# A change to a kernel

A Trainium2 kernel in raw Bass. Each change is traced through the code before it is run; then its result is given, and at the end why.

## The inputs

From the reference program:

~~~python
kernel_name = 'mk_prb_d1_jaxref_r8_bfec6f'
_drawn_inputs = setup_inputs
def setup_inputs(seed: int=0):
    np.random.seed(seed)
    _w = jnp.asarray
    def _L0_attn_setup():
        import jax, jax.numpy as jnp
        import numpy as np
        HEAD_NUM = 16
        NEG_BIG = 1000000.0
        key = jax.random.key(seed)
        ks = jax.random.split(key, 5)
        E = 128
        B, S = (1, 512)
        x = jax.random.normal(ks[0], (B, S, E), dtype=jnp.float32)
        W1 = jax.random.normal(ks[1], (E, 3 * E), dtype=jnp.float32) * (1.0 / np.sqrt(E))
        b1 = jax.random.normal(ks[2], (3 * E,), dtype=jnp.float32) * 0.02
        Wp = jax.random.normal(ks[3], (E, E), dtype=jnp.float32) * (1.0 / np.sqrt(E))
        bp = jax.random.normal(ks[4], (E,), dtype=jnp.float32) * 0.02
        return {'x': x, 'W1': W1, 'b1': b1, 'Wp': Wp, 'bp': bp}
    _L0_attn_in = _L0_attn_setup()
    def _L0_ffn_setup():
        import jax, jax.numpy as jnp
        import numpy as np
        TOP_K = 2
        def _ffn(x, gw, uw, dw):
            return jax.nn.silu(x @ gw.T) * (x @ uw.T) @ dw.T
        key = jax.random.key(seed)
        ks = jax.random.split(key, 8)
        w = lambda k, shape: jax.random.normal(k, shape, jnp.float32) * 0.02
        return dict(x=jax.random.normal(ks[0], (4, 256, 128), jnp.float32), gate_w=w(ks[1], (8, 128)), expert_gate=w(ks[2], (8, 352, 128)), expert_up=w(ks[3], (8, 352, 128)), expert_down=w(ks[4], (8, 128, 352)), shared_gate=w(ks[5], (352, 128)), shared_up=w(ks[6], (352, 128)), shared_down=w(ks[7], (128, 352)))
    _L0_ffn_in = _L0_ffn_setup()
    _d = {'L0_attn_x': _L0_attn_in['x'], 'L0_attn_W1': _L0_attn_in['W1'], 'L0_attn_b1': _L0_attn_in['b1'], 'L0_attn_Wp': _L0_attn_in['Wp'], 'L0_attn_bp': _L0_attn_in['bp'], 'L0_ffn_gate_w': _L0_ffn_in['gate_w'], 'L0_ffn_expert_gate': _L0_ffn_in['expert_gate'], 'L0_ffn_expert_up': _L0_ffn_in['expert_up'], 'L0_ffn_expert_down': _L0_ffn_in['expert_down'], 'L0_ffn_shared_gate': _L0_ffn_in['shared_gate'], 'L0_ffn_shared_up': _L0_ffn_in['shared_up'], 'L0_ffn_shared_down': _L0_ffn_in['shared_down']}
    _x0 = _d['L0_attn_x']
    _d['L0_attn_x'] = jax.random.normal(jax.random.fold_in(jax.random.key(seed), 1), (8, 512, 128), dtype=_x0.dtype)
    del _x0
    return _d
def setup_inputs(seed=0):
    import zlib
    import numpy as np
    out = dict(_drawn_inputs(seed))
    spreads = {}
    factors = {'L0_attn_b1': 17.328,
     'L0_attn_bp': 15.961,
     'L0_ffn_gate_w': 8.0,
     'L0_ffn_expert_gate': 8.0,
     'L0_ffn_expert_up': 8.0,
     'L0_ffn_expert_down': 8.0,
     'L0_ffn_shared_gate': 5.959,
     'L0_ffn_shared_up': 5.908,
     'L0_ffn_shared_down': 5.937}
    for name, (base, spread) in spreads.items():
        noise = np.random.default_rng([zlib.crc32(name.encode()), seed]).standard_normal(out[name].shape)
        drawn = base * np.exp(spread * noise) if base else spread * noise
        out[name] = jnp.asarray(drawn.astype(out[name].dtype))
    for name, factor in factors.items():
        out[name] = (out[name] * factor).astype(out[name].dtype)
    return out
~~~

## The kernel

This version passes the check below. Parts that the changes do not touch are left out, as marked.

~~~python
from contextlib import ExitStack
import concourse.bass as bass
from concourse import mybir
F32 = mybir.dt.float32
F32R = mybir.dt.float32r
BF16 = mybir.dt.bfloat16
I32 = mybir.dt.int32
U32 = mybir.dt.uint32
ALU = mybir.AluOpType
ACT = mybir.ActivationFunctionType
AX = mybir.AxisListType
P = 128
E = 128
B, S = 8, 512
T = B * S
H = 16
D = E // H
NB = S // P
NT = T // P
HG = 4
NG = H // HG
NX = 8
F = 352
FC = 3
FR = F - 2 * P
NTILE = 2 * T // P + NX
SLOTS = NTILE * P
NPAIR = NTILE // 2
PR = 2 * P
SCALE = float(D) ** -0.5
EPS = 1e-5
NEG = -1.0e30
NU = 11
ST_KB = [0, 0, 0, 0, 1, 1, 1, 1, 2, 2, 3]
ST_HEADS = [[0], [1], [2], [3], [0], [1], [2], [3], [0, 1], [2, 3], [0, 1, 2, 3]]
MX_QB = [0, 1, 1, 2, 2, 2, 2, 3, 3, 3, 3]
MX_HEADS = [[0, 1, 2, 3], [0, 1], [2, 3], [0], [1], [2], [3], [0], [1], [2], [3]]
UB = NG * NU
AHEAD = NU + 6
AV_UNITS = [4, 8, 10, 11]
PRIME_AO, PRIME_T, PRIME_F, PRIME_ATOUT = 2, 2, 1, 1
def attention_moe_kernel(nc, x, w_qkv, b_qkv, w_out, b_out, gate_w, e_gu, e_down, s_gu, s_down, out):
    x_tok = x.rearrange("b s e -> (b s) e")
    out_tok = out.rearrange("b s e -> (b s) e")
    q_rows = nc.dram_tensor("q_rows", [H, 3 * D, S], F32, kind="Internal").ap()
    k_rows = nc.dram_tensor("k_rows", [H, 3 * D, S], F32, kind="Internal").ap()
    sorted_x = nc.dram_tensor("sorted_x", [SLOTS, E], F32, kind="Internal").ap()
    sorted_y = nc.dram_tensor("sorted_y", [SLOTS, E], F32, kind="Internal").ap()
    att_T = nc.dram_tensor("att_T", [B, E, S], F32, kind="Internal").ap()
    with ExitStack() as ctx:
        def sb(name, shape, dt=F32, stack=ctx):
            return stack.enter_context(nc.sbuf_tensor(name, shape, dt))
        def ps(name, shape, stack=ctx):
            return stack.enter_context(nc.psum_tensor(name, shape, F32))
        def sem(name):
            return ctx.enter_context(nc.semaphore(name))
# ... lines 57 to 59 left out
        before = sb("before", [P, P], BF16)
# ... lines 61 to 84 left out
        attn = ExitStack()
        q_bd, k_st = [], []
        for i in range(2):
            q_bd.append(sb(f"q_bd{i}", [P, H, S], F32R, attn))
            k_st.append(sb(f"k_st{i}", [P, NG, S], F32R, attn))
        v32 = [sb(f"v32_{i}", [P, NB, H, 32], F32, attn) for i in range(2)]
        q_hi = sb("q_hi", [P, S], F32R, attn)
# ... lines 92 to 99 left out
        m_row = [sb(f"m_row{g}", [HG * NB, P], F32R, attn) for g in range(NG)]
        one_row = sb("one_row", [1, S], F32, attn)
        inv_sum = sb("inv_sum", [P, NB * HG], F32, attn)
        logit = sb("logit", [P, NT, NX], F32, attn)
# ... lines 104 to 106 left out
        hot_bf = sb("hot_bf", [P, NT + 1, NX], BF16, attn)
        rank = sb("rank", [P, NT + 1, NX], F32, attn)
        four = sb("four", [P, NT, NX // 2], F32, attn)
        two = sb("two", [P, NT, NX // 4], F32, attn)
# ... lines 111 to 114 left out
        rows_i = sb("rows_i", [P, NX], I32, attn)
        rows_f = sb("rows_f", [P, NX], F32, attn)
        end_row = sb("end_row", [P, NX], F32, attn)
        base_row = sb("base_row", [P, NX], F32, attn)
        past = sb("past", [1, NTILE, NX], F32, attn)
        tile_f = sb("tile_f", [1, NTILE], F32, attn)
        first = ExitStack()
        x_all = sb("x_all", [P, NT, E], F32, first)
        first.close()
        probs = sb("probs", [P, NU, S], F32, attn)
        attn.close()
        ffn = ExitStack()
        egu = sb("egu", [P, NX, 2, F], F32, ffn)
        edn = sb("edn", [P, NX, FC, E], F32, ffn)
        sb("rest_of_batch_buffers", [P, (H + NG) * S - NX * (2 * F + FC * E)], F32, ffn)
        xg = [sb(f"xg{i}", [P, 2, E], F32, ffn) for i in range(2)]
        xgT = [sb(f"xgT{i}", [P, 2, P], F32, ffn) for i in range(2)]
        sg = sb("sg", [P, 2, F], F32, ffn)
        hid = sb("hid", [P, 2, F], F32, ffn)
        hidT = [sb(f"hidT{i}", [P, FC, 2, P], F32, ffn) for i in range(2)]
        y_sb = [sb(f"y_sb{i}", [P, 2, E], F32, ffn) for i in range(2)]
        s_sig = sb("s_sig", [P, FC, S], F32, ffn)
        s_hid = [sb(f"s_hid{i}", [P, FC, S], F32, ffn) for i in range(2)]
        a_in = [sb(f"a_in{i}", [P, S], F32, ffn) for i in range(2)]
        x_in = [sb(f"x_in{i}", [P, NB, E], F32, ffn) for i in range(2)]
        resT = sb("resT", [P, S], F32, ffn)
        picked = [sb(f"picked{i}", [P, 2, NB, E], F32, ffn) for i in range(2)]
        o_sb = [sb(f"o_sb{i}", [P, NB, E], F32, ffn) for i in range(2)]
        ffn.close()
        bank = [ps(f"bank{i}", [P, S]) for i in range(8)]
        st_bank, mx_bank, av_bank = bank[0:2], bank[2:4], bank[4:6]
        row_bank, proj_bank = bank[6], bank[7]
        x_ld = [sem(f"x_ld{i}") for i in range(4)]
        w_early, w_late, egu_ld = sem("w_early"), sem("w_late"), sem("egu_ld")
        consts, cleared, ones_set = sem("consts"), sem("cleared"), sem("ones_set")
        fill_done = sem("fill_done")
        stats, std_done = sem("stats"), sem("std_done")
        vec_p, stat1, o_half = sem("vec_p"), sem("stat1"), sem("o_half")
        xn_done, xT_done, xnT_done = sem("xn_done"), sem("xT_done"), sem("xnT_done")
        lg_done, lg_kept = sem("lg_done"), sem("lg_kept")
        vec = sem("vec")
        z_ready, e_ready, hot_ready, count_done, counts_kept, base_ready, routed = (
            sem(n) for n in ("z_ready", "e_ready", "hot_ready", "count_done", "counts_kept", "base_ready", "routed"))
        scattered, columns_set, vec_r = sem("scattered"), sem("columns_set"), sem("vec_r")
        qk_proj, qk_hi, qk_split = sem("qk_proj"), sem("qk_hi"), sem("qk_split")
        q_wr, k_wr = sem("q_wr"), sem("k_wr")
        qk_ld = [sem(f"qk_ld{i}") for i in range(2)]
        v_proj, v_biased, v_tr, v_ready = sem("v_proj"), sem("v_biased"), sem("v_tr"), sem("v_ready")
        mx_done, red_done, m_tr, m_ready = sem("mx_done"), sem("red_done"), sem("m_tr"), sem("m_ready")
        m_ld = [sem(f"m_ld{g}") for g in range(NG)]
        st_done, exp_done, masked, av_done, av_out, t_done = (sem(n) for n in ("st_done", "exp_done", "masked", "av_done", "av_out", "t_done"))
        inv_done, a_done, f_done, aT_ready, aT_st = (sem(n) for n in ("inv_done", "a_done", "f_done", "aT_ready", "aT_st"))
        xg_ld = [sem(f"xg_ld{i}") for i in range(2)]
        y_st = [sem(f"y_st{i}") for i in range(2)]
        xg_tr, xgT_done, gu_done, sg_done, hid_done, hid_tr, hidT_done, y_done, y_out = (
            sem(n) for n in ("xg_tr", "xgT_done", "gu_done", "sg_done", "hid_done", "hid_tr", "hidT_done", "y_done", "y_out"))
        sgu_done, ssig_done, shid_done, res_done, res_out, o_tr, o_base, o_sum = (
            sem(n) for n in ("sgu_done", "ssig_done", "shid_done", "res_done", "res_out", "o_tr", "o_base", "o_sum"))
        s_ld = [sem(f"s_ld{i}") for i in range(2)]
        got = [sem(f"got{i}") for i in range(2)]
        o_st = [sem(f"o_st{i}") for i in range(2)]
        block = ctx.enter_context(nc.Block())
        def half(b, par, n):
            if isinstance(b, int):
                return (b + n) // 2
            return b[1] + (par + n) // 2
        def at(b, par):
            return b if isinstance(b, int) else 2 * b[1] + par
        def shift(t, par, d):
            if isinstance(t, int):
                return t + d, (t + d) % 2
            return ("r", t[1] + (par + d) // 2), (par + d) % 2
        def loads_of(t):
            return t.rearrange("(g j) r t -> j r g t", j=HG)
        @block.sync
        def _(sp):
            for i in range(4):
                n = T // 4
                sp.dma_start(x_all[:, i * NT // 4:(i + 1) * NT // 4, :],
                             x_tok[i * n:(i + 1) * n, :].rearrange("(n p) e -> p n e", p=P)).then_inc(x_ld[i], 16)
                if i == 0:
                    sp.dma_start(gate[:], gate_w).then_inc(w_early, 16)
                    sp.dma_start(wqkv[:], w_qkv).then_inc(w_early, 16)
                    sp.dma_start(bqkv[:], b_qkv).then_inc(w_early, 16)
            def constant_rows(par):
                for g in range(NG):
                    sp.dma_start(k_st[par][P - 1:P, g, :].bitcast(F32), one_row[:]).then_inc(w_late, 16)
            sp.wait_ge(ones_set, 1)
            sp.wait_ge(cleared, 1)
            constant_rows(0)
            def split_rows_out(b, par):
                n = at(b, par)
                for c, (hi, lo, rows, done) in enumerate(((q_hi, q_lo, q_rows, q_wr), (k_hi, k_lo, k_rows, k_wr))):
                    sp.wait_ge(qk_split, sp.snap(2 * n + c + 1))
                    order = (hi, hi, lo) if c == 0 else (hi, lo, hi)
                    for r in range(3):
                        sp.dma_start(rows[:, r * D:(r + 1) * D, :], order[r][:].bitcast(F32)).then_inc(done, 16)
            def split_rows_in(b, par):
                n = at(b, par)
                sp.wait_ge(q_wr, sp.snap(48 * (n + 1)))
                sp.wait_ge(k_wr, sp.snap(48 * (n + 1)))
                for j in range(HG):
                    strip = slice(32 * j, 32 * j + 3 * D)
                    sp.dma_start(q_bd[par][strip, j:H:HG, :].bitcast(F32), loads_of(q_rows)[j]).then_inc(qk_ld[par], 16)
                    sp.dma_start(k_st[par][strip, :, :].bitcast(F32), loads_of(k_rows)[j]).then_inc(qk_ld[par], 16)
            def max_row_in(b, par, g):
                n = at(b, par)
                sp.wait_ge(m_ready, sp.snap(NG * n + g + 1))
                sp.dma_start(q_bd[par][P - 1:P, HG * g:HG * (g + 1), :].bitcast(F32), m_row[g][:].bitcast(F32)).then_inc(m_ld[g], 16)
            split_rows_out(0, 0)
            sp.wait_ge(cleared, 2)
            split_rows_in(0, 0)
            half_rows = SLOTS // P // 2 * E
            sp.wait_ge(cleared, 3)
            for i in range(2):
                sp.dma_start(sorted_x.rearrange("(p k) e -> p (k e)", p=P)[:, i * half_rows:(i + 1) * half_rows],
                             q_bd[1][:, 0:half_rows // S, :].bitcast(F32).rearrange("p h s -> p (h s)")).then_inc(fill_done, 16)
            sp.wait_ge(qk_ld[0], 16 * 2 * HG)
            max_row_in(0, 0, 0)
            split_rows_out(1, 1)
            sp.wait_ge(fill_done, 32)
            split_rows_in(1, 1)
            for g in range(1, NG - 1):
                max_row_in(0, 0, g)
            constant_rows(1)
            sp.dma_start(wout[:], w_out).then_inc(w_late, 16)
            sp.dma_start(bout[:], b_out).then_inc(w_late, 16)
            sp.dma_start(sgu[:], s_gu).then_inc(w_late, 16)
            sp.dma_start(sdn[:, 0:2, :], s_down[0:2 * P, :].rearrange("(c f) e -> f c e", f=P)).then_inc(w_late, 16)
            sp.dma_start(sdn[0:FR, 2, :], s_down[2 * P:F, :]).then_inc(w_late, 16)
            def attention(b, par, more, more2):
                n = at(b, par)
                nxt, _ = shift(b, par, 1)
                nxt2, _ = shift(b, par, 2)
                max_row_in(b, par, NG - 1)
                if more:
                    max_row_in(nxt, 1 - par, 0)
                if more2:
                    sp.wait_ge(qk_ld[1 - par], sp.snap(16 * 2 * HG * (half(b, par, 1) + 1)))
                    split_rows_out(nxt2, par)
                if more:
                    max_row_in(nxt, 1 - par, 1)
                if more2:
                    sp.wait_ge(st_done, sp.snap(UB * (n + 1)))
                    split_rows_in(nxt2, par)
                if more:
                    max_row_in(nxt, 1 - par, 2)
                dst = sp.snap(n * E) if not isinstance(n, int) else n * E
                sp.wait_ge(aT_ready, sp.snap(n + 1 + PRIME_ATOUT))
                sp.dma_start(att_T.rearrange("b e s -> (b e) s")[bass.ds(dst, E), :], a_T[:]).then_inc(aT_st, 16)
            with sp.Fori(0, B // 2 - 1) as i:
                for par in range(2):
                    attention(("r", i), par, True, True)
            attention(B - 2, 0, True, False)
            sp.wait_ge(st_done, UB * (B - 1))
            sp.dma_start(egu[:], e_gu).then_inc(egu_ld, 16)
            for c in range(2):
                sp.dma_start(edn[:, :, c, :], e_down[:, c * P:(c + 1) * P, :].rearrange("x f e -> f x e")).then_inc(egu_ld, 16)
# ... lines 273 to 277 left out
            def pair_rows(t, n):
                start = sp.snap(n * PR) if not isinstance(n, int) else n * PR
                return t[bass.ds(start, PR), :].rearrange("(k p) e -> p k e", p=P)
            for t in range(2):
                sp.dma_start(xg[t][:], pair_rows(sorted_x, t)).then_inc(xg_ld[t], 16)
            def expert_pair(t, par, load, store):
                n = at(t, par)
                if load:
                    sp.wait_ge(xg_tr, sp.snap(n + 1))
                    sp.dma_start(xg[par][:], pair_rows(sorted_x, n + 2)).then_inc(xg_ld[par], 16)
                if store:
                    sp.wait_ge(y_out, sp.snap(n - 1))
                    sp.dma_start(pair_rows(sorted_y, n - 2), y_sb[par][:]).then_inc(y_st[par], 16)
# ... lines 291 to 297 left out
            def last_in(b, par):
                n = at(b, par)
                src = n * E if isinstance(n, int) else sp.snap(n * E)
                tok = n * S if isinstance(n, int) else sp.snap(n * S)
                sp.dma_start(a_in[par][:], att_T.rearrange("b e s -> (b e) s")[bass.ds(src, E), :]).then_inc(s_ld[par], 16)
                sp.dma_start(x_in[par][:], x_tok[bass.ds(tok, S), :].rearrange("(n p) e -> p n e", p=P)).then_inc(s_ld[par], 16)
            def last_out(b, par):
                n = at(b, par)
                tok = n * S if isinstance(n, int) else sp.snap(n * S)
                sp.wait_ge(o_sum, sp.snap(n + 1))
                sp.dma_start(out_tok[bass.ds(tok, S), :].rearrange("(n p) e -> p n e", p=P), o_sb[par][:]).then_inc(o_st[par], 16)
# ... lines 309 to 320 left out
        def _(pool):
# ... lines 322 to 327 left out
            for k in range(2):
                ins = pool.memset(k_st[k][:].bitcast(F32), 0.0)
            ins.then_inc(cleared, 1)
            pool.memset(q_bd[0][:].bitcast(F32), 0.0).then_inc(cleared, 1)
# ... lines 332 to 351 left out
            def link(ins):
                chain[0] += 1
                ins.then_inc(vec_r, 1)
                pool.wait_ge(vec_r, chain[0])
            def over_experts(out, t, op):
                link(pool.tensor_tensor(four[:], t[:, :, 0:4], t[:, :, 4:8], op))
                link(pool.tensor_tensor(two[:], four[:, :, 0:2], four[:, :, 2:4], op))
                link(pool.tensor_tensor(out, two[:, :, 0], two[:, :, 1], op))
            def mask_block(n, g, kb):
                pool.wait_ge(exp_done, n * UB + g * NU + AV_UNITS[kb])
                first = ([0] + AV_UNITS)[kb]
                heads = len(ST_HEADS[first])
                w = S - kb * P
                diag = probs[:, first:AV_UNITS[kb], 0:heads * w].rearrange("p u (h w) -> p u h w", h=heads)[:, :, :, 0:P]
                pool.affine_select(out=diag, in_=diag, compare_op=ALU.is_ge, fill=0.0, base=0,
                                   pattern=[[0, HG // heads], [0, heads], [1, P]], channel_multiplier=-1).then_inc(masked, 1)
            for kb in range(NB):
                mask_block(0, 0, kb)
            pool.wait_ge(base_ready, 1)
            link(pool.tensor_tensor(slot[:], rank[:, 0:NT, :], base_row[:, None, :].broadcast_to(each), ALU.add))
            for c in range(2):
                link(pool.tensor_tensor(hot[c][:], hot[c][:], slot[:], ALU.mult))
                over_experts(slot_f[:, c, :], hot[c], ALU.add)
            pool.tensor_copy(slot_idx[:], slot_f[:]).then_inc(routed, 1)
            def scatter(n):
                for c in range(2):
                    pool.indirect_dma_start(sorted_x, bass.IndirectOffsetOnAxis(ap=slot_idx[:, c, n:n + 1], axis=0),
                                            xn_rows[:, n, :], None).then_inc(scattered, 16)
# ... lines 380 to 402 left out
        def _(pe):
            def project(n, c, done):
                pe.matmul(proj_bank[:], wqkv[:, c, :], xnT[:, bass.ds(n * S, S)], start=True, stop=True).then_inc(done, 1)
            def v_transposes(n):
                pe.wait_ge(v_biased, n + 1)
                for k in range(NB):
                    ins = pe.transpose(proj_bank[:, k * P:(k + 1) * P], vT[:, k * P:(k + 1) * P], ident[:])
                ins.then_inc(v_tr, 1)
            def max_unit(n, par, u):
                g, k = divmod(u, NU)
                qb, heads = MX_QB[k], MX_HEADS[k]
                w = (qb + 1) * P
                dst = mx_bank[u % 2]
                if isinstance(n, int) and n == 0:
                    dst = first_mx_bank[u % 3]
                    if u >= 3:
                        pe.wait_ge(red_done, u - 2)
                else:
                    pe.wait_ge(red_done, n * UB + u - 1)
                for i, j in enumerate(heads):
                    pe.matmul(dst[:, i * w:(i + 1) * w], q_bd[par][0:P - 1, HG * g + j, qb * P:(qb + 1) * P],
                              k_st[par][0:P - 1, g, 0:w], start=(i == 0), stop=False, skip_group_check=True)
                nh = len(heads)
                diag = dst[:, 0:nh * w].rearrange("p (h w) -> p h w", h=nh)[:, :, qb * P:w]
                pe.matmul(diag, ident_bf[:], mask_qk[:, 0:nh, :], start=False, stop=True, skip_group_check=True).then_inc(mx_done, 1)
            def max_transposes(n, g):
                pe.wait_ge(red_done, n * UB + NU * (g + 1))
                pe.transpose(row_bank[0:HG * NB, 0:P], neg_max[:, g].rearrange("p h n -> p (h n)"), ident[:]).then_inc(m_tr, 1)
            def score_unit(n, par, g, u):
                kb, heads = ST_KB[u], ST_HEADS[u]
                w = S - kb * P
                dst = st_bank[(g * NU + u) % 2]
                nh = len(heads)
                if not (isinstance(n, int) and n * UB + g * NU + u < 2):
                    pe.wait_ge(exp_done, n * UB + g * NU + u - 1)
                h0 = HG * g + heads[0]
                pe.matmul(dst[:, 0:nh * w], k_st[par][:, g, kb * P:(kb + 1) * P], q_bd[par][:, h0:h0 + nh, kb * P:S],
                          start=True, stop=True).then_inc(st_done, 1)
            def value_bundle(n, par, g, kb):
                pe.wait_ge(masked, (n * NG + g) * NB + kb + 1)
                dst = av_bank[g % 2]
                if kb == 0:
                    pe.wait_ge(av_out, n * NG + g - 1 + PRIME_AO)
                for j in range(HG):
                    u, lo = [(j, 0), (4 + j, 0), (8 + j // 2, j % 2 * 2 * P), (10, j * P)][kb]
                    w = S - kb * P
                    ins = pe.matmul(dst[32 * j:32 * j + 32, kb * P:S], v32[par][:, kb, HG * g + j, :], probs[:, u, lo:lo + w],
                                    start=(kb == 0), stop=(kb == NB - 1), skip_group_check=True)
                ins.then_inc(av_done, 1)
            def to_tokens(n, g, more):
                pe.wait_ge(av_out, n * NG + g + 1 + PRIME_AO)
                if more or g == 0:
                    pe.wait_ge(m_ready, (n + 1) * NG + g)
                else:
                    pe.wait_ge(a_done, n * NG + g)
                for k in range(NB):
                    ins = pe.transpose(row_bank[:, k * P:(k + 1) * P], av_sb[g % 2][:, k * P:(k + 1) * P], ident[:])
                ins.then_inc(t_done, 1)
            def to_features(n):
                pe.wait_ge(a_done, (n + 1) * NG)
                for k in range(NB):
                    ins = pe.transpose(row_bank[:, k * P:(k + 1) * P], a_tok[:, k, :], ident[:])
                ins.then_inc(f_done, 1)
            def x_transposes(b):
                pe.wait_ge(xn_done, b + 1)
                if b >= 2:
                    pe.wait_ge(xnT_done, b - 1)
                for n in range(NB):
                    ins = pe.transpose(bank[b % 2][:, n * P:(n + 1) * P], xn_rows[:, b * NB + n, :], ident[:])
                ins.then_inc(xT_done, 1)
            def router(b):
                pe.wait_ge(xnT_done, b + 1)
                for n in range(b * NB, (b + 1) * NB):
                    ins = pe.matmul(lg_bank[:, n * NX:(n + 1) * NX], xnT[:, n * P:(n + 1) * P], gate[:],
                                    start=(n == 0), stop=True, skip_group_check=True)
                ins.then_inc(lg_done, 1)
            def first_project(n, c):
                if n or c:
                    pe.wait_ge(qk_split, 2 * n + c)
                pe.wait_ge(xnT_done, n + 1)
                project(n, c, v_proj if c == 2 else qk_proj)
            lg_bank = bank[5]
            first_mx_bank = [bank[2], bank[3], bank[5]]
            pe.wait_ge(consts, 1)
            pe.wait_ge(w_early, 48)
            x_transposes(0)
            first_project(0, 0)
            x_transposes(1)
            x_transposes(2)
            first_project(0, 1)
            x_transposes(3)
            for b in range(3):
                router(b)
            for b in range(4, 6):
                x_transposes(b)
                router(b - 1)
            x_transposes(6)
            x_transposes(7)
            for b in range(5, 8):
                router(b)
            def token_counts():
                pe.wait_ge(hot_ready, 1)
                pe.wait_ge(v_ready, 1)
                all_blocks = proj_bank[:, 0:(NT + 1) * NX].rearrange("p (n x) -> p n x", x=NX)
                pe.matmul(all_blocks, before[:], hot_bf[:], start=True, stop=False, skip_group_check=True)
                for m in range(NT):
                    ins = pe.matmul(all_blocks[:, m + 1:, :], ones_bf[:], hot_bf[:, m:m + 1, :].broadcast_to([P, NT - m, NX]),
                                    start=False, stop=(m == NT - 1), skip_group_check=True)
                ins.then_inc(count_done, 1)
            pe.wait_ge(consts, 3)
            pe.wait_ge(qk_ld[0], 16 * 2 * HG)
            pe.wait_ge(w_late, 16 * NG)
            pe.wait_ge(lg_kept, 1)
            for u in range(NU):
                max_unit(0, 0, u)
            first_project(1, 0)
            max_transposes(0, 0)
            for u in range(NU, AHEAD):
                max_unit(0, 0, u)
            first_project(1, 1)
            pe.wait_ge(m_ld[0], 16)
            for u in range(NU):
                score_unit(0, 0, 0, u)
                for v in range(AHEAD + 3 * u, min(AHEAD + 3 * u + 3, UB)):
                    max_unit(0, 0, v)
                if u == 3:
                    pe.wait_ge(m_ready, 1)
                    max_transposes(0, 1)
                if u == 3:
                    pe.wait_ge(qk_split, 4)
                    project(0, 2, v_proj)
                if u == 5:
                    v_transposes(0)
                if u == 7:
                    pe.wait_ge(m_ready, 2)
                    max_transposes(0, 2)
                if u == 8:
                    pe.wait_ge(v_ready, 1)
                    value_bundle(0, 0, 0, 0)
                    token_counts()
            pe.wait_ge(m_ready, 3)
            pe.wait_ge(counts_kept, 1)
            def attention(b, par, more, more2):
                n = at(b, par)
                for k in range(NG):
                    g = (k + 1) % NG
                    sn, spar = (n, par) if g else (n + 1, 1 - par)
                    for u in range(NU):
                        if g or more:
                            if u == 0:
                                pe.wait_ge(m_ld[g], 16 * (sn + 1))
                                if g == 0:
                                    pe.wait_ge(v_ready, sn + 1)
                            score_unit(sn, spar, g, u)
                        if more:
                            if k == 0 and u == 0:
                                pe.wait_ge(qk_ld[1 - par], 16 * 2 * HG * (half(b, par, 1) + 1))
                            max_unit(n + 1, 1 - par, k * NU + u)
                        if u == 0:
                            value_bundle(n, par, k, 1)
                        if u == 1:
                            value_bundle(n, par, k, 2)
                        if u == 2:
                            value_bundle(n, par, k, 3)
                        if u == 3 and k == 0:
                            pe.wait_ge(aT_ready, n + PRIME_ATOUT)
                            max_transposes(n, NG - 1)
                        if u == 3 and k and more:
                            pe.wait_ge(a_done, n * NG + k)
                            max_transposes(n + 1, k - 1)
                        if u == 5:
                            to_tokens(n, k, more)
                        if u == 6 and (g or more):
                            value_bundle(sn, spar, g, 0)
                        if u == 8 and k == NG - 1:
                            to_features(n)
                        s = k * NU + u
                        if more and s == 4:
                            pe.wait_ge(qk_split, 2 * (n + 2))
                            project(n + 1, 2, v_proj)
                        if more and s == 8:
                            v_transposes(n + 1)
                        if more2 and s == 13:
                            pe.wait_ge(v_ready, n + 2)
                            project(n + 2, 0, qk_proj)
                        if more2 and s == 18:
                            pe.wait_ge(qk_split, 2 * (n + 2) + 1)
                            project(n + 2, 1, qk_proj)
            with pe.Fori(0, B // 2 - 1) as i:
                for par in range(2):
                    attention(("r", i), par, True, True)
            attention(B - 2, 0, True, False)
            attention(B - 1, 1, False, False)
            g_bank, u_bank = bank[0:2], bank[2:4]
            xgT_bank, hidT_bank, y_bank = bank[4], bank[5:7], bank[7]
            pe.wait_ge(aT_ready, B + PRIME_ATOUT)
            pe.wait_ge(exp_done, B * UB)
            pe.wait_ge(columns_set, 2)
            pe.wait_ge(egu_ld, 16 * 4)
            pe.wait_ge(w_late, 16 * (2 * NG + 5))
            def load_columns(step):
                clamped = "DVE clamps the expert before it multiplies"
                _, cols = nc.values_load_multi_w_load_instructions(
                    columns[0:1, bass.ds(step, 1), :].rearrange("o s c -> o (s c)"), engines=[mybir.EngineType.PE], min_val=0,
                    max_val=(NX - 1) * 2 * F, skip_runtime_bounds_check_because=clamped)
                return [c if k < 2 else nc.s_assert_within(c, 0, (NX - 1) * FC * E, skip_runtime_bounds_check_because=clamped)
                        for k, c in enumerate(cols)]
            def x_step(t, par):
                n = at(t, par)
                pe.wait_ge(xg_ld[par], 16 * (half(t, par, 0) + 1))
                for k in range(2):
                    ins = pe.transpose(xgT_bank[:, k * P:(k + 1) * P], xg[par][:, k, :], ident[:])
                ins.then_inc(xg_tr, 1)
            def gate_up(t, par, cols):
                pe.wait_ge(xgT_done, at(t, par) + 1)
                w = egu[:].rearrange("p x a f -> p (x a f)")
                for k in range(2):
                    pe.matmul(g_bank[k][:, 0:F], xgT[par][:, k, :], w[:, bass.ds(cols[k], F)], start=True, stop=True)
                    pe.matmul(u_bank[k][:, 0:F], xgT[par][:, k, :], w[:, bass.ds(cols[k] + F, F)], start=True, stop=True).then_inc(gu_done, 1)
            def down(t, par, cols):
                n = at(t, par)
                pe.wait_ge(hidT_done, n + 1)
                if not (isinstance(n, int) and n == 0):
                    pe.wait_ge(y_out, n)
                w = edn[:].rearrange("p x c e -> p (x c e)")
                for k in range(2):
                    for c in range(FC):
                        m = min(P, F - c * P)
                        ins = pe.matmul(y_bank[:, k * E:(k + 1) * E], hidT[par][0:m, c, k, :], w[0:m, bass.ds(cols[2 + k] + c * E, E)],
                                        start=(c == 0), stop=(c == FC - 1))
                ins.then_inc(y_done, 1)
            def hid_transposes(t, par):
                pe.wait_ge(hid_done, 2 * at(t, par) + 2)
                for k in range(2):
                    for c in range(FC):
                        m = min(P, F - c * P)
                        col = (c % 2 * 2 + k) * P
                        ins = pe.transpose(hidT_bank[c // 2][0:m, col:col + P], hid[:, k, c * P:c * P + m], ident[:])
                ins.then_inc(hid_tr, 1)
# ... lines 642 to 663 left out
            def shared_up(t, par):
                n = at(t, par)
                for c in range(FC):
                    m = min(P, F - c * P)
                    if not (isinstance(n, int) and n == 0):
                        pe.wait_ge(shid_done, FC * (n - 1) + c + 1)
                    for a in range(2):
                        ins = pe.matmul(bank[2 * c + a][0:m, :], sgu[:, a, c * P:c * P + m], xnT[:, bass.ds(n * S, S)], start=True, stop=True)
                    ins.then_inc(sgu_done, 1)
# ... lines 673 to 683 left out
            def back_to_tokens(t, par):
                n = at(t, par)
                pe.wait_ge(res_out, n + 1)
                if not (isinstance(n, int) and n == 0):
                    pe.wait_ge(o_base, n)
                for k in range(NB):
                    ins = pe.transpose(tok_bank[:, k * P:(k + 1) * P], resT[:, k * P:(k + 1) * P], ident[:])
                ins.then_inc(o_tr, 1)
# ... lines 692 to 702 left out
        @block.scalar
        def _(act):
            def split_high(n, c):
                dst, wr = ((q_hi, q_wr), (k_hi, k_wr))[c]
                act.wait_ge(qk_proj, 2 * n + c + 1)
                if not (isinstance(n, int) and n == 0):
                    act.wait_ge(wr, 48 * n)
                act.activation(dst[:], proj_bank[:], ACT.Identity, bias=bqkv[:, c:c + 1]).then_inc(qk_hi, 1)
            def first_std(i):
                act.wait_ge(stats, i + 1)
                q = slice(i * NT // 4, (i + 1) * NT // 4)
                act.activation(std[:, q], var[:, q], ACT.Sqrt).then_inc(std_done, 1)
            def xT_out(b):
                act.wait_ge(xT_done, b + 1)
                act.activation(xnT[:, b * S:(b + 1) * S], bank[b % 2][:], ACT.Copy).then_inc(xnT_done, 1)
            act.wait_ge(w_early, 48)
            first_std(0)
            xT_out(0)
            first_std(1)
            split_high(0, 0)
            xT_out(1)
            first_std(2)
            xT_out(2)
            xT_out(3)
            split_high(0, 1)
            xT_out(4)
            first_std(3)
            for b in range(5, 8):
                xT_out(b)
            act.wait_ge(lg_done, B)
            act.activation(lg[:].rearrange("p n x -> p (n x)"), bank[5][:, 0:NT * NX], ACT.Copy).then_inc(lg_kept, 1)
            act.wait_ge(z_ready, 1)
            act.activation(prob[:], logit[:], ACT.Exp).then_inc(e_ready, 1)
            split_high(1, 0)
            split_high(1, 1)
            def exp_unit(n, g, u):
                w = (S - ST_KB[u] * P) * len(ST_HEADS[u])
                act.wait_ge(st_done, n * UB + g * NU + u + 1)
                if u in (0, 4, 8, 10) and not (isinstance(n, int) and n + g == 0):
                    k = (0, 4, 8, 10).index(u)
                    act.wait_ge(av_done, (n * NG + g - 1) * NB + k + 1)
                act.activation(probs[:, u, 0:w], st_bank[(g * NU + u) % 2][:, 0:w], ACT.Exp, scale=SCALE).then_inc(exp_done, 1)
            def values_out(n, g):
                act.wait_ge(av_done, (n * NG + g + 1) * NB)
                act.wait_ge(t_done, n * NG + g - 1 + PRIME_T)
                act.activation(av_sb[g % 2][:], av_bank[g % 2][:], ACT.Copy).then_inc(av_out, 1)
            def attention(b, par, more, more2):
                n = at(b, par)
                for k in range(NG):
                    g = (k + 1) % NG
                    for u in range(NU):
                        if g or more:
                            exp_unit(n if g else n + 1, g, u)
                        if u == 3:
                            values_out(n, k)
                        s = k * NU + u
                        if more2 and s == 13:
                            split_high(n + 2, 0)
                        if more2 and s == 18:
                            split_high(n + 2, 1)
            for u in range(NU):
                exp_unit(0, 0, u)
                if u == 9:
                    act.wait_ge(count_done, 1)
                    act.activation(rank[:].rearrange("p n x -> p (n x)"), proj_bank[:, 0:(NT + 1) * NX], ACT.Copy).then_inc(counts_kept, 1)
            with act.Fori(0, B // 2 - 1) as i:
                for par in range(2):
                    attention(("r", i), par, True, True)
            attention(B - 2, 0, True, False)
            attention(B - 1, 1, False, False)
            g_bank, xgT_bank, y_bank = bank[0:2], bank[4], bank[7]
            def x_out(t, par):
                n = at(t, par)
                act.wait_ge(xg_tr, n + 1)
                if not (isinstance(n, int) and n < 2):
                    act.wait_ge(gu_done, 2 * n - 2)
                act.activation(xgT[par][:].rearrange("p k m -> p (k m)"), xgT_bank[:, 0:PR], ACT.Copy).then_inc(xgT_done, 1)
            def sigmoid_part(t, par):
                n = at(t, par)
                for k in range(2):
                    act.wait_ge(gu_done, 2 * n + k + 1)
                    if not (isinstance(n, int) and n < 1):
                        act.wait_ge(hid_done, 2 * n + k - 1)
                    act.activation(sg[:, k, :], g_bank[k][:, 0:F], ACT.Silu).then_inc(sg_done, 1)
            def result(t, par):
                n = at(t, par)
                act.wait_ge(y_done, n + 1)
                if not (isinstance(n, int) and n < 2):
                    act.wait_ge(y_st[par], 16 * half(t, par, 0))
                act.activation(y_sb[par][:].rearrange("p k e -> p (k e)"), y_bank[:, 0:2 * E], ACT.Copy).then_inc(y_out, 1)
            def expert_step(t, par, has_t, has_next, has_1):
                if has_t:
                    sigmoid_part(t, par)
                if has_next:
                    x_out(*shift(t, par, 1))
                if has_1:
                    result(*shift(t, par, -1))
            act.wait_ge(f_done, B + PRIME_F)
# ... lines 801 to 809 left out
            def shared_sigmoid(t, par):
                n = at(t, par)
                for c in range(FC):
                    m = min(P, F - c * P)
                    act.wait_ge(sgu_done, FC * n + c + 1)
                    if not (isinstance(n, int) and n == 0):
                        act.wait_ge(shid_done, FC * (n - 1) + c + 1)
                    act.activation(s_sig[0:m, c, :], bank[2 * c][0:m, :], ACT.Silu).then_inc(ssig_done, 1)
            def result_out(t, par):
                n = at(t, par)
                act.wait_ge(res_done, n + 1)
                if not (isinstance(n, int) and n == 0):
                    act.wait_ge(o_tr, n)
                act.activation(resT[:], bank[6][:], ACT.Identity, bias=bout[:, 0:1]).then_inc(res_out, 1)
# ... lines 824 to 832 left out
        def _(dve):
            chain = [0]
            def link(ins):
                chain[0] += 1
                ins.then_inc(vec, 1)
                dve.wait_ge(vec, chain[0])
            dve.memset(one_row[:], 1.0).then_inc(ones_set, 1)
            link(dve.memset(columns[:], 0))
            for i, (s_, n_) in enumerate(((av_out, PRIME_AO), (t_done, PRIME_T), (f_done, PRIME_F), (aT_ready, PRIME_ATOUT), (aT_st, 16))):
                dve.memset(primed[:, i:i + 1], 0.0).then_inc(s_, n_)
            QT = NT // 4
            def block_stats(i):
                dve.wait_ge(x_ld[i], 16)
                for n in range(i * QT, (i + 1) * QT):
                    ins = dve.bn_stats(bn[:, n, :], x_all[:, n, :])
                ins.then_inc(stat1, 1)
            def variance(i):
                q = slice(i * QT, (i + 1) * QT)
                dve.wait_ge(stat1, i + 1)
                for n in range(i * QT, (i + 1) * QT):
                    ins = dve.bn_aggr(mv[:, n, :], bn[:, n, :])
                link(ins)
                dve.tensor_scalar(var[:, q], mv[:, q, 1], EPS, None, ALU.add).then_inc(stats, 1)
# ... lines 856 to 866 left out
            def split_low(n, c):
                hi, lo, wr = ((q_hi, q_lo, q_wr), (k_hi, k_lo, k_wr))[c]
                dve.wait_ge(qk_hi, 2 * n + c + 1)
                if not (isinstance(n, int) and n == 0):
                    dve.wait_ge(wr, 48 * n)
                dve.scalar_tensor_tensor(out=lo[:], in0=proj_bank[:], scalar=bqkv[:, c:c + 1], in1=hi[:].bitcast(F32),
                                         op0=ALU.add, op1=ALU.subtract).then_inc(qk_split, 1)
            def value_bias(n):
                dve.wait_ge(v_proj, n + 1)
                if not (isinstance(n, int) and n == 0):
                    dve.wait_ge(v_tr, n)
                dve.tensor_scalar(vT[:], proj_bank[:], bqkv[:, 2:3], None, ALU.add).then_inc(v_biased, 1)
            def value_rows(n, par):
                dve.wait_ge(v_tr, n + 1)
                if not (isinstance(n, int) and n < 2):
                    dve.wait_ge(av_done, (n - 1) * NG * NB)
                dve.tensor_copy(v32[par][:].rearrange("p n h c -> p (n h) c")[:, :, 0:D],
                                proj_bank[:].rearrange("p (n d) -> p n d", d=D)).then_inc(v_ready, 1)
            dve.wait_ge(w_early, 48)
            block_stats(0)
# ... lines 887 to 917 left out
            dve.tensor_tensor(hot_bf[:, 0:NT, :], hot[0][:], hot[1][:], ALU.add).then_inc(hot_ready, 1)
            link(dve.scalar_tensor_tensor(out=pick[:], in0=best[0][:], scalar=1e-20, in1=best[1][:], op0=ALU.add, op1=ALU.add))
            link(dve.reciprocal(pick[:], pick[:]))
            for c in range(2):
                link(dve.tensor_tensor(topw[:, c, :], best[c][:], pick[:], ALU.mult))
            def reduce_unit(n, u):
                g, k = divmod(u, NU)
                qb, heads = MX_QB[k], MX_HEADS[k]
                w, nh = (qb + 1) * P, len(heads)
                src = [bank[2], bank[3], bank[5]][u % 3] if isinstance(n, int) and n == 0 else mx_bank[u % 2]
                dve.wait_ge(mx_done, n * UB + u + 1)
                dve.tensor_reduce(neg_max[:, g, heads[0]:heads[0] + nh, qb],
                                  src[:, 0:nh * w].rearrange("p (h w) -> p h w", h=nh), AX.X, ALU.max,
                                  negate=True).then_inc(red_done, 1)
            def max_rows(n, g):
                dve.wait_ge(m_tr, n * NG + g + 1)
                if not (isinstance(n, int) and n == 0):
                    dve.wait_ge(m_ld[g], 16 * n)
                dve.tensor_copy(m_row[g][:], row_bank[0:HG * NB, 0:P]).then_inc(m_ready, 1)
            def normalise(n, g):
                dve.wait_ge(t_done, n * NG + g + 1 + PRIME_T)
                o = row_bank[:].rearrange("p (n c) -> p n c", c=32)
                dve.reciprocal(inv_sum[:], o[:, :, D]).then_inc(inv_done, 1)
                dve.wait_ge(inv_done, n * NG + g + 1)
                if g == 0:
                    dve.wait_ge(f_done, n + PRIME_F)
                dve.tensor_tensor(a_tok[:, :, g * HG * D:(g + 1) * HG * D].rearrange("p n (h d) -> p n h d", d=D),
                                  row_bank[:].rearrange("p (n h c) -> p n h c", h=HG, c=32)[:, :, :, 0:D],
                                  inv_sum[:].rearrange("p (n h) -> p n h", h=HG)[:, :, :, None].broadcast_to([P, NB, HG, D]),
                                  ALU.mult).then_inc(a_done, 1)
            for u in range(UB):
                reduce_unit(0, u)
                if u == NU - 1:
                    split_low(1, 0)
                    max_rows(0, 0)
                if u == AHEAD - 1:
                    split_low(1, 1)
                if u == AHEAD + 12:
                    max_rows(0, 1)
                    value_bias(0)
                if u == AHEAD + 18:
                    value_rows(0, 0)
            max_rows(0, 2)
            dve.wait_ge(counts_kept, 1)
            link(dve.tensor_scalar(rows_i[:], rank[:, NT, :], float(P - 1), None, ALU.add))
            link(dve.tensor_scalar(rows_i[:], rows_i[:], -P, None, ALU.bitwise_and))
            link(dve.tensor_copy(rows_f[:], rows_i[:]))
            link(dve.tensor_tensor_scan(end_row[:], ones_f[:], rows_f[:], 0.0, ALU.mult, ALU.add))
            dve.tensor_tensor(base_row[:], end_row[:], rows_f[:], ALU.subtract).then_inc(base_ready, 1)
            tiles = [1, NTILE, NX]
            link(dve.tensor_tensor(past[:], end_row[0:1, None, :].broadcast_to(tiles), tile_start[:, :, None].broadcast_to(tiles), ALU.is_le))
            link(dve.tensor_reduce(tile_f[:], past[:], AX.X, ALU.add))
            pairs = tile_f[:].rearrange("o (p k) -> o p k", k=2)
            dve.tensor_scalar(columns[:, 0:NPAIR, 0:2], pairs, float(NX - 1), float(2 * F), ALU.min, ALU.mult).then_inc(columns_set, 1)
            dve.tensor_scalar(columns[:, 2:NPAIR + 2, 2:4], pairs, float(NX - 1), float(FC * E), ALU.min, ALU.mult).then_inc(columns_set, 1)
            def attention(b, par, more, more2):
                n = at(b, par)
                for k in range(NG):
                    for u in range(NU):
                        s = k * NU + u
                        if more:
                            reduce_unit(n + 1, s)
                        if u == 3 and k == 0:
                            max_rows(n, NG - 1)
                        if u == 3 and k and more:
                            max_rows(n + 1, k - 1)
                        if u == 6:
                            normalise(n, k)
                        if more and s == 4:
                            value_bias(n + 1)
                        if more and s == 8:
                            value_rows(n + 1, 1 - par)
                        if more2 and s == 13:
                            split_low(n + 2, 0)
                        if more2 and s == 18:
                            split_low(n + 2, 1)
                        if u == 9 and k == NG - 1:
                            dve.wait_ge(f_done, n + 1 + PRIME_F)
                            dve.wait_ge(aT_st, 16 * (n + 1))
                            dve.tensor_copy(a_T[:], row_bank[:]).then_inc(aT_ready, 1)
# ... lines 998 to 1003 left out
            def hidden(t, par):
                n = at(t, par)
                if not (isinstance(n, int) and n < 1):
                    dve.wait_ge(hid_tr, n)
                for k in range(2):
                    dve.wait_ge(sg_done, 2 * n + k + 1)
                    dve.tensor_tensor(hid[:, k, :], sg[:, k, :], u_bank[k][:, 0:F], ALU.mult).then_inc(hid_done, 1)
            def hiddenT_out(t, par):
                n = at(t, par)
                dve.wait_ge(hid_tr, n + 1)
                if not (isinstance(n, int) and n < 2):
                    dve.wait_ge(y_done, n - 1)
                dve.tensor_copy(hidT[par][:, 0:2].rearrange("p c k m -> p (c k m)"), hidT_bank[0][:])
                dve.tensor_copy(hidT[par][0:FR, 2].rearrange("p k m -> p (k m)"), hidT_bank[1][0:FR, 0:PR]).then_inc(hidT_done, 1)
# ... lines 1018 to 1025 left out
            def shared_hidden(t, par):
                n = at(t, par)
                for c in range(FC):
                    m = min(P, F - c * P)
                    dve.wait_ge(ssig_done, FC * n + c + 1)
                    if c == 0 and not (isinstance(n, int) and n < 2):
                        dve.wait_ge(res_done, n - 1)
                    dve.tensor_tensor(s_hid[par][0:m, c, :], s_sig[0:m, c, :], bank[2 * c + 1][0:m, :], ALU.mult).then_inc(shid_done, 1)
# ... lines 1034 to 1061 left out
_OUTS = [((B, S, E), "float32")]
def kernel(L0_attn_x, L0_attn_W1, L0_attn_b1, L0_attn_Wp, L0_attn_bp, L0_ffn_gate_w, L0_ffn_expert_gate,
# ... lines 1064 to 1079 left out
    for name, a in laid_out.items():
        a = np.ascontiguousarray(a)
        arrays[f"in_{name}"] = a
        args[name] = nc.dram_tensor(f"in_{name}", a.shape, mybir.dt.from_np(a.dtype), kind="ExternalInput").ap()
    (shape, dtype), = _OUTS
    out = nc.dram_tensor("out_0", shape, mybir.dt.from_np(np.dtype(dtype)), kind="ExternalOutput").ap()
# ... lines 1086 to 1089 left out
~~~

## The check

Each version is built for the chip and then run in the instruction-level simulator with its race detector on. The run must end, and the outputs must be finite and agree with the reference within bounds. A version can fail by a data race, a semaphore race, a deadlock, NaN or inf, wrong values, a read of memory that it has not written, or a refusal by the build. The simulator fills memory that was never written with NaN and refuses most reads of bytes that still belong to an earlier tile.

## Change 1, to the kernel above

~~~diff
--- before.py
+++ after.py
@@ -145,6 +145,7 @@
         st_bank, mx_bank, av_bank = bank[0:2], bank[2:4], bank[4:6]
         row_bank, proj_bank = bank[6], bank[7]
         x_ld = [sem(f"x_ld{i}") for i in range(4)]
+        ones_ld = [sem(f"ones_ld{i}") for i in range(2)]
         w_early, w_late, egu_ld = sem("w_early"), sem("w_late"), sem("egu_ld")
         consts, cleared, ones_set = sem("consts"), sem("cleared"), sem("ones_set")
         fill_done = sem("fill_done")
@@ -198,7 +199,7 @@
                     sp.dma_start(bqkv[:], b_qkv).then_inc(w_early, 16)
             def constant_rows(par):
                 for g in range(NG):
-                    sp.dma_start(k_st[par][P - 1:P, g, :].bitcast(F32), one_row[:]).then_inc(w_late, 16)
+                    sp.dma_start(k_st[par][P - 1:P, g, :].bitcast(F32), one_row[:]).then_inc(ones_ld[par], 16)
             sp.wait_ge(ones_set, 1)
             sp.wait_ge(cleared, 1)
             constant_rows(0)
@@ -234,9 +235,9 @@
             split_rows_out(1, 1)
             sp.wait_ge(fill_done, 32)
             split_rows_in(1, 1)
+            constant_rows(1)
             for g in range(1, NG - 1):
                 max_row_in(0, 0, g)
-            constant_rows(1)
             sp.dma_start(wout[:], w_out).then_inc(w_late, 16)
             sp.dma_start(bout[:], b_out).then_inc(w_late, 16)
             sp.dma_start(sgu[:], s_gu).then_inc(w_late, 16)
@@ -502,7 +503,7 @@
                 router(b)
             def token_counts():
                 pe.wait_ge(hot_ready, 1)
-                pe.wait_ge(v_ready, 1)
+                pe.wait_ge(qk_split, 2)
                 all_blocks = proj_bank[:, 0:(NT + 1) * NX].rearrange("p (n x) -> p n x", x=NX)
                 pe.matmul(all_blocks, before[:], hot_bf[:], start=True, stop=False, skip_group_check=True)
                 for m in range(NT):
@@ -511,12 +512,14 @@
                 ins.then_inc(count_done, 1)
             pe.wait_ge(consts, 3)
             pe.wait_ge(qk_ld[0], 16 * 2 * HG)
-            pe.wait_ge(w_late, 16 * NG)
+            pe.wait_ge(ones_ld[0], 16 * NG)
             pe.wait_ge(lg_kept, 1)
             for u in range(NU):
                 max_unit(0, 0, u)
+            max_transposes(0, 0)
+            token_counts()
+            pe.wait_ge(counts_kept, 1)
             first_project(1, 0)
-            max_transposes(0, 0)
             for u in range(NU, AHEAD):
                 max_unit(0, 0, u)
             first_project(1, 1)
@@ -539,9 +542,8 @@
                 if u == 8:
                     pe.wait_ge(v_ready, 1)
                     value_bundle(0, 0, 0, 0)
-                    token_counts()
             pe.wait_ge(m_ready, 3)
-            pe.wait_ge(counts_kept, 1)
+            pe.wait_ge(ones_ld[1], 16 * NG)
             def attention(b, par, more, more2):
                 n = at(b, par)
                 for k in range(NG):
@@ -599,7 +601,7 @@
             pe.wait_ge(exp_done, B * UB)
             pe.wait_ge(columns_set, 2)
             pe.wait_ge(egu_ld, 16 * 4)
-            pe.wait_ge(w_late, 16 * (2 * NG + 5))
+            pe.wait_ge(w_late, 16 * 5)
             def load_columns(step):
                 clamped = "DVE clamps the expert before it multiplies"
                 _, cols = nc.values_load_multi_w_load_instructions(
@@ -733,6 +735,8 @@
             act.activation(lg[:].rearrange("p n x -> p (n x)"), bank[5][:, 0:NT * NX], ACT.Copy).then_inc(lg_kept, 1)
             act.wait_ge(z_ready, 1)
             act.activation(prob[:], logit[:], ACT.Exp).then_inc(e_ready, 1)
+            act.wait_ge(count_done, 1)
+            act.activation(rank[:].rearrange("p n x -> p (n x)"), proj_bank[:, 0:(NT + 1) * NX], ACT.Copy).then_inc(counts_kept, 1)
             split_high(1, 0)
             split_high(1, 1)
             def exp_unit(n, g, u):
@@ -762,9 +766,6 @@
                             split_high(n + 2, 1)
             for u in range(NU):
                 exp_unit(0, 0, u)
-                if u == 9:
-                    act.wait_ge(count_done, 1)
-                    act.activation(rank[:].rearrange("p n x -> p (n x)"), proj_bank[:, 0:(NT + 1) * NX], ACT.Copy).then_inc(counts_kept, 1)
             with act.Fori(0, B // 2 - 1) as i:
                 for par in range(2):
                     attention(("r", i), par, True, True)
@@ -948,8 +949,9 @@
             for u in range(UB):
                 reduce_unit(0, u)
                 if u == NU - 1:
+                    max_rows(0, 0)
+                if u == NU + 2:
                     split_low(1, 0)
-                    max_rows(0, 0)
                 if u == AHEAD - 1:
                     split_low(1, 1)
                 if u == AHEAD + 12:
~~~

### Trace

1. The hunks, in order.
- Two new semaphores, `ones_ld[0]` and `ones_ld[1]`.
- `constant_rows(par)` increments `ones_ld[par]` in place of `w_late`. It writes partition 127 of `k_st[par]`.
- On the sync queue, `constant_rows(1)` moves ahead of `max_row_in(0, 0, 1)` and `max_row_in(0, 0, 2)`.
- `token_counts` waits `qk_split` 2 in place of `v_ready` 1. It writes `proj_bank` (bank 7).
- PE waits `ones_ld[0]` 64 in place of `w_late` 64. `max_transposes(0, 0)`, `token_counts()` and the `counts_kept` wait now precede `first_project(1, 0)`.
- The `token_counts` call at u == 8 goes, and the wait before `attention` becomes `ones_ld[1]` 64.
- The late PE wait on `w_late` becomes 80.
- ACT's copy into `rank` moves from inside the exp loop to just after `e_ready`.
- On DVE, `max_rows(0, 0)` stays at u = 10, and `split_low(1, 0)` moves from u = 10 to u = 13.

2. Semaphore totals. NG = 4, so each `constant_rows` call issues 4 DMAs, or 64 on its own semaphore. Both waits on `ones_ld` ask for the full 64, so no partial count can satisfy them. The Trainium skill's DMA page states that only the full increment of every DMA counted means that all data has landed.

   What remains on `w_late` is `wout`, `bout`, `sgu` and two parts of `sdn`: 5 DMAs, 80. The old total was 2·4+5 = 13 DMAs, which agrees with 8 moved and 5 kept. `w_late, 16 * 5` is therefore reachable and complete. Any wait on it in unprinted lines is not visible, and the printed ones are consistent.

3. Does the moved `constant_rows(1)` collide with another write of `k_st[1]`? Pool clears `k_st[0]` and `k_st[1]` and raises `cleared` once. The sync queue passed `cleared` 1 before `constant_rows(0)`. `split_rows_in(1, 1)` writes strips `32 * j` to `32 * j + 24`, so the last ends at partition 120 and partition 127 is disjoint. `max_row_in` writes `q_bd`, a different buffer. The source `one_row` is covered by `ones_set`.

   Readers: `max_unit` takes `k_st[par][0:P - 1, ...]`, partitions 0 to 126. The first read of partition 127 of `k_st[1]` is `score_unit(1, 1, 0, 0)` in `attention` for n = 0 at k = 3. PE passes `ones_ld[1]` 64 before that call. This closes.

4. Does partition 127 of `k_st[0]` land before its first read? That read is `score_unit(0, 0, 0, 0)`, which follows `pe.wait_ge(ones_ld[0], 16 * NG)` on the same queue. Closed.

5. Is `proj_bank` free when the earlier `token_counts` writes it? Its last users are the q and k projections of block 0. ACT reads each in `split_high` and increments `qk_hi`; DVE's `split_low` waits on that, reads the bank and increments `qk_split`. `qk_split` 2 thus follows all four reads, ACT's through DVE. The value projection of block 0 now comes later, at u = 3, so dropping the `v_ready` wait leaves no value rows in the bank to protect.

6. Are the operands of `token_counts` ready? `hot_bf[:, 0:NT, :]` is written by the DVE instruction that increments `hot_ready`, and `token_counts` waits for it. `consts` 3 has been passed. The initialisation of `before`, `ones_bf` and row NT of `hot_bf` stands in left-out lines, so it cannot be checked here. The count covers 33·8 = 264 columns of 512, inside one bank; the first matmul has `start=True` over every column, and the others add to it.

7. Can PE, ACT and DVE lock on the earlier counts?
- PE: max units 0 to 10, `max_transposes(0, 0)` after `red_done` 11, then `token_counts`.
- DVE: raises `hot_ready` before any `reduce_unit`, so `red_done` 11 implies it. After reduce 10 it waits for `m_tr` 1, which PE issues before the counts.
- ACT: raises `e_ready` before waiting for `count_done`, so DVE's routing is not held by that wait.

   PE's `count_done` releases ACT, ACT's `counts_kept` releases PE, and PE then issues `first_project(1, 0)`. No cycle exists.

8. Is the bank handed on safely from the counts to block 1? `first_project(1, 0)` comes after `counts_kept`, so the ACT read into `rank` is complete before the overwrite. ACT then waits `qk_proj` 3, writes `q_hi` and raises `qk_hi` to 3. `q_wr` 48 comes from `split_rows_out(0, 0)`, which does not depend on the counts.

   `project(0, 2)` at u = 3 waits `qk_split` 4. `v_transposes(0)` waits `v_biased` 1. At u = 8 `pe.wait_ge(v_ready, 1)` remains, so the DVE read of value rows still precedes `project(1, 2)` at s = 4 of `attention`. The removed call took no needed wait away.

9. Does `split_low(1, 0)` at u = 13 stall the max units? DVE reduces units 11, 12 and 13 first. Max unit 13 waits `red_done` 11, so PE can supply it after `first_project(1, 0)`. DVE then waits `qk_hi` 3, which ACT can raise. Max unit 16 waits `red_done` 14, already given by reduce 13. `first_project(1, 1)` waits `qk_split` 3, given by `split_low(1, 0)`. DVE reduces 14 to 16 and waits `qk_hi` 4 at u = AHEAD − 1 = 16, which `first_project(1, 1)` leads to.

   The sync queue reaches `split_rows_out(1, 1)` after `m_ready` 1, which DVE raises at u = 10 before either split. The chain advances.

10. Row bank. `max_transposes(0, 0)` writes bank 6 and DVE's `max_rows(0, 0)` reads it after `m_tr` 1. `max_transposes(0, 1)` waits `m_ready` 1, so it cannot overwrite an unread row. Bank 6 is not `proj_bank`, so DVE's read and PE's count matmuls touch different banks.

11. Is `rank` safe to write earlier? It lies before `first` and `probs` in the `attn` stack and does not share bytes with `x_all`, whose space `probs` reuses. Its printed readers are DVE after `counts_kept` and Pool after `base_ready`, which DVE raises after `counts_kept`. ACT reading PSUM and writing fp32 to SBUF is the same instruction as before. The exp loop, without the `count_done` wait, still takes `st_done` for each bank and `av_done` for later reuse of `probs`.

12. Later trips. In `attention` for a middle n, `m_ld`, `qk_ld`, `v_ready` and `qk_split` are untouched; `qk_split` 2(n+2) counts the same two splits per block. For the last block no constant row or count is issued again, and `ones_ld` is never waited on again. The two added semaphores are small against the 256 that the Trainium skill's overview gives for the core, of which some are reserved.

13. Forecast: no fault follows from the printed lines. The riskiest new access is the count matmul into `proj_bank` ahead of block 1's projection. It is closed before by `pe.wait_ge(qk_split, 2)` and after by `pe.wait_ge(counts_kept, 1)`. The remaining doubt lies in the left-out lines that initialise row NT of `hot_bf`. The version should pass.

Verdict before the run: it passes the check (chance of passing: 88 in 100).

### Result

The version passed the check.

## Why change 1 passed

A near version failed with a semaphore race:

~~~text
SemaphoreRace: SP (I-117) increments semaphore 105:w_late from 128 to 144 and is not ordered after PE (I-1602)'s wait for it >= 128, which can be met by SP (I-109) (incremented it to 80), SP (I-110) (incremented it to 96), SP (I-111) (incremented it to 112), SP (I-112) (incremented it to 128) and also by SP (I-110) (incremented it to 96), SP (I-111) (incremented it to 112), SP (I-112) (incremented it to 128) and this update: on hardware the wait may pass after either.
~~~

From that version to this one:

~~~diff
--- before.py
+++ after.py
@@ -146,4 +146,5 @@
         row_bank, proj_bank = bank[6], bank[7]
         x_ld = [sem(f"x_ld{i}") for i in range(4)]
+        ones_ld = [sem(f"ones_ld{i}") for i in range(2)]
         w_early, w_late, egu_ld = sem("w_early"), sem("w_late"), sem("egu_ld")
         consts, cleared, ones_set = sem("consts"), sem("cleared"), sem("ones_set")
@@ -199,5 +200,5 @@
             def constant_rows(par):
                 for g in range(NG):
-                    sp.dma_start(k_st[par][P - 1:P, g, :].bitcast(F32), one_row[:]).then_inc(w_late, 16)
+                    sp.dma_start(k_st[par][P - 1:P, g, :].bitcast(F32), one_row[:]).then_inc(ones_ld[par], 16)
             sp.wait_ge(ones_set, 1)
             sp.wait_ge(cleared, 1)
@@ -512,5 +513,5 @@
             pe.wait_ge(consts, 3)
             pe.wait_ge(qk_ld[0], 16 * 2 * HG)
-            pe.wait_ge(w_late, 16 * NG)
+            pe.wait_ge(ones_ld[0], 16 * NG)
             pe.wait_ge(lg_kept, 1)
             for u in range(NU):
@@ -543,5 +544,5 @@
                     value_bundle(0, 0, 0, 0)
             pe.wait_ge(m_ready, 3)
-            pe.wait_ge(w_late, 16 * 2 * NG)
+            pe.wait_ge(ones_ld[1], 16 * NG)
             def attention(b, par, more, more2):
                 n = at(b, par)
@@ -601,5 +602,5 @@
             pe.wait_ge(columns_set, 2)
             pe.wait_ge(egu_ld, 16 * 4)
-            pe.wait_ge(w_late, 16 * (2 * NG + 5))
+            pe.wait_ge(w_late, 16 * 5)
             def load_columns(step):
                 clamped = "DVE clamps the expert before it multiplies"
~~~

The place that could break most easily is PE's new wait before `attention`, which must prove that partition 127 of `k_st[1]` holds ones before `score_unit` reads it for block 1. It holds because `constant_rows(1)` alone increments `ones_ld[1]`: four DMAs, 64 in all, and the wait asks for 64.

The near version put this wait on `w_late`, at 128. There `constant_rows(0)` gave 64 and `constant_rows(1)` took it to 128, but `wout` and four more loads followed on the same semaphore. The waits between them, for `m_ready` 2 and 3 in `max_row_in`, are met before PE reaches this wait, so they do not hold the loads behind it. The message shows SP (I-117), likely the `wout` load, raising it from 128 to 144 unordered with PE (I-1602): the wait can be met by I-109 to I-112, or by I-110, I-111, I-112 and I-117 without I-109. Then one ones row might not have landed.

The deciding rule is in the message. The DMA page agrees that DMAs in flight sharing a semaphore can satisfy a count for each other. The kernel before the change shows no 128 wait in its printed lines. Its 64 wait was protected because `constant_rows(1)` followed `max_row_in` calls waiting `m_ready`, which PE's later work brings. Its last wait takes all 13 DMAs, as 80 takes all 5 now.

On a chip. No chip run of this version is shown, and a pass in the simulator leaves that open.

The trace in hindsight. The forecast was right. Step 2 decided it: each `ones_ld` semaphore totals 64 and is waited at 64, and `w_late` keeps 5 loads, waited at 80, so no later increment can stand in for an earlier one. Step 3 names the row those counts protect. Step 13 ranks the count matmul as the riskiest access; the near run shows the shared `w_late` count as the one that broke. Step 6 left open the initialisation of `before`, `ones_bf` and row NT of `hot_bf` in left-out lines; the pass settles that for the simulator. Step 2 left open other `w_late` waits in unprinted lines, settled the same way.

To carry over. When a wait is added part-way through a semaphore's DMA increments, check whether later DMAs on it are ordered after that wait or after the increments that it counts; if they are ordered after neither, the count does not show which transfers landed.
